# A change to a kernel

A Trainium2 kernel in raw Bass. Each change is traced through the code before it is run; then its result is given, and at the end why.

## The inputs

From the reference program:

~~~python
kernel_name = 'mk_vit_tower_cls_d1_tok_img1024_r4_31c033'
~~~

The reference program's inputs, by name, type and shape:

~~~text
x: float32 [64, 3, 96, 96]
cls_tok: float32 [1, 1, 256]
L0_tok_W: float32 [256, 768]
L0_tok_b: float32 [256]
L0_tok_pos_embd: float32 [1, 36, 256]
L0_attn_Wq: float32 [256, 256]
L0_attn_Wk: float32 [256, 256]
L0_attn_Wv: float32 [256, 256]
L0_attn_Wo: float32 [256, 256]
L0_ffn_gate_w: float32 [16, 256]
L0_ffn_gate_bias: float32 [16]
L0_ffn_w1: float32 [16, 128, 256]
L0_ffn_w2: float32 [16, 256, 128]
L0_ffn_w3: float32 [16, 128, 256]
L0_ffn_ws1: float32 [128, 256]
L0_ffn_ws2: float32 [256, 128]
L0_ffn_ws3: float32 [128, 256]
~~~

## The kernel

This version passes the check below. Parts that the changes do not touch are left out, as marked.

~~~python
from contextlib import ExitStack
import numpy as np
import concourse.bass as bass
from concourse import mybir
ALU = mybir.AluOpType
ACT = mybir.ActivationFunctionType
AX = mybir.AxisListType
F32 = mybir.dt.float32
F32R = mybir.dt.float32r
BF16 = mybir.dt.bfloat16
P = 128
B, N, D = 64, 37, 256
HEADS, HD = 16, 16
PC = 6
E, TOPK = 16, 4
GROUPS, TOPG = 4, 2
ITERS = 8
IMGS = B // ITERS
TOK = IMGS * N
TILES = -(-TOK // P)
ROWS = [min(P, TOK - P * t) for t in range(TILES)]
PAIRS = IMGS // 2
HG = 8
NE = E + 1
# ... lines 25 to 33 stand in the diff
        def sb(name, shape, dt=F32):
            return ctx.enter_context(nc.sbuf_tensor(name, shape, dt))
        wp_s = sb("wp_s", [P, PC, D])
        tab = sb("tab", [P, TILES, D])
        w_s = sb("w_s", [P, 4, 2, D])
        gate_s = sb("gate_s", [P, 2, E])
        gb_s = sb("gb_s", [P, TILES, E])
        wexp_h = sb("wexp_h", [P, NE, 6, P], F32R)
        wexp_l = sb("wexp_l", [P, NE, 6, P], F32R)
        id_s = sb("id_s", [P, P])
        idb_s = sb("idb_s", [P, N], BF16)
        causal_s = sb("causal_s", [P, HG, N], BF16)
        hmask_s = sb("hmask_s", [P, HG])
        vmask_s = sb("vmask_s", [2 * N, D])
        below_s = sb("below_s", [P, E, E])
        half_s = sb("half_s", [P, 1])
        eps_s = sb("eps_s", [P, 1])
        shared_s = sb("shared_s", [P, 1])
        x_s = sb("x_s", [P, PC, TOK])
        h_nat = sb("h_nat", [P, TILES, D])
        xn = sb("xn", [P, TILES, D])
# ... lines 55 to 61 stand in the diff
        rstd = sb("rstd", [P, 2, TILES])
        qT = sb("qT", [P, 2, IMGS, N])
        kT = sb("kT", [P, 2, IMGS, N])
        oT = qT[:].rearrange("p g m t -> p g (m t)")
# ... lines 66 to 68 left out
        ecmp = work[:, 0:2 * TILES * E * E].rearrange("p (s t e f) -> p s t e f", s=2, t=TILES, e=E)
        causal_f = work[:, 0:HG * N].rearrange("p (h k) -> p h k", h=HG)
# ... lines 71 to 73 left out
        bdv = sb("bdv", [2 * N, IMGS, D])
# ... lines 75 to 78 left out
        lg = sb("lg", [P, TILES, E])
        lg1 = sb("lg1", [P, TILES, E])
        sc = sb("sc", [P, TILES, E])
        biased = sb("biased", [P, TILES, E])
        gmax = sb("gmax", [P, TILES, GROUPS])
        gcmp = sb("gcmp", [P, 2, TILES, GROUPS, GROUPS])
        grank = sb("grank", [P, TILES, GROUPS])
        keep = sb("keep", [P, TILES, GROUPS])
        kneg = sb("kneg", [P, TILES, GROUPS])
        sm = sb("sm", [P, TILES, E])
        rank = sb("rank", [P, TILES, E])
        comb = sb("comb", [P, TILES, E])
        combT = sb("combT", [E, TOK])
# ... lines 92 to 95 left out
        g_h = sb("g_h", [P, 2, TOK], F32R)
        g_l = sb("g_l", [P, 2, TOK], F32R)
        yo = sb("yo", [P, 2, TOK])
        front = [ctx.enter_context(nc.psum_tensor(f"front{b}", [P, 512], F32)) for b in range(4)]
# ... lines 100 to 122 stand in the diff
            before = 0
            for name, n in FILL.items():
                if name == slot:
                    return range(before - 1, before - 1 + n)
                before += n
# ... lines 128 to 158 stand in the diff
            pool.memset(eps_s[:], EPS).then_inc(S["init"], 1)
            pool.memset(shared_s[:], 0.5).then_inc(S["init"], 1)
# ... lines 161 to 172 stand in the diff
                if j is not None:
                    for k in passes(slot):
                        if k + 1 < NE:
                            weigh(j, k + 1)
# ... lines 177 to 210 stand in the diff
                        split_weights(range(4 * p, min(4 * p + 4, NE)))
                    if p < PAIRS:
                        if p + 1 < PAIRS:
# ... lines 214 to 220 stand in the diff
                    experts(j, f"att{p}b")
                experts(j, "wo")
                rstds(i, 1, "h2_agg", "h2_var", "h2_rstd")
                for slot in ("norm2", "turn2", "route0", "route1", "route2"):
                    experts(j, slot)
            iteration(0, None)
            with pool.Fori(1, ITERS) as i:
                iteration(i, i - 1)
            for slot in FILL:
                experts(ITERS - 1, slot)
        @block.scalar
        def _(act):
            act.dma_start(x_s[:], xT[0]).then_inc(S["x_in"], 16)
            def experts(j, slot):
# ... lines 235 to 283 stand in the diff
                                ACT.Copy).then_inc(S["pt_ok"], 1)
                    experts(j, f"att{p}b")
# ... lines 286 to 310 stand in the diff
            with act.Fori(1, ITERS - 1) as i:
                iteration(i, i - 1, True)
            iteration(ITERS - 1, ITERS - 2, False)
            for slot in FILL:
                experts(ITERS - 1, slot)
            act.wait_ge(S["yo_ok"], ITERS)
            act.dma_start(out[:, :, (ITERS - 1) * TOK:ITERS * TOK], yo[:]).then_inc(S["stored"], 16)
            act.wait_ge(S["stored"], 16 * ITERS)
# ... lines 319 to 393 stand in the diff
                        hmask_s[:, None, :, None].to_broadcast([P, 2, HG, N]),
                        ALU.mult).then_inc(S["bdk0"], 1)
                heads_apart(0)
# ... lines 397 to 411 stand in the diff
                                front[g][0:SPAN, 0:HG * N].rearrange("p (h k) -> p h k", h=HG),
                                nmax[0:SPAN, p % 2, HG * g:HG * g + HG, None].to_broadcast([SPAN, HG, N]), ALU.add)
                        a.then_inc(S["s_sub"], 1)
                        if p + 1 < PAIRS:
# ... lines 416 to 479 stand in the diff
                iteration(i, i - 1)
            for slot in FILL:
# ... lines 482 to 487 stand in the diff
                pe.matmul(o, stat_h, mov_h, start=first, stop=False)
                pe.matmul(o, stat_h, mov_l, start=False, stop=False)
# ... lines 490 to 504 stand in the diff
                m.then_inc(S["y_ps"], 1)
            def experts(j, slot):
                if j is None:
# ... lines 508 to 566 stand in the diff
                                pe.matmul(o, idb_s[:], causal_s[:].rearrange("k h q -> k (h q)"),
                                          start=True, stop=False)
                                m = pe.matmul(o, qT[:, g, 2 * p + im], bdk[:, g, im], start=False, stop=True)
                        m.then_inc(S["s_ps"], 1)
# ... lines 571 to 581 stand in the diff
                                m = pe.transpose(front[2 + hf][0:2 * N, P * c:P * c + SPAN],
                                                 ex[0:SPAN, q % 2, h:h + 2].rearrange("p h k -> p (h k)"),
                                                 id_s[0:SPAN, 0:SPAN])
# ... lines 585 to 592 stand in the diff
                                    m = pe.matmul(front[2][32 * c:32 * c + 32, col:col + N],
                                                  bdv[:, 2 * q + im, P * hf + 32 * c:P * hf + 32 * c + 32],
# ... lines 595 to 634 stand in the diff
    def rows(a):
        return np.ascontiguousarray(a.reshape(-1, P, a.shape[-1]).transpose(1, 0, 2))
    def tiled(a):
        full = np.zeros((TILES * P, a.shape[-1]), a.dtype)
# ... lines 639 to 641 left out
    G = x.shape[-1] // 16
    patches = x.reshape(B, 3, G, 16, G, 16).transpose(1, 3, 5, 0, 2, 4).reshape(PC * P, B, G * G)
    xT = np.zeros((PC * P, B, N), x.dtype)
    xT[:, :, 1:] = patches
    xT = xT.reshape(PC, P, ITERS, TOK).transpose(2, 1, 0, 3)
    pos = np.concatenate([inp["cls_tok"][0], inp["L0_tok_pos_embd"][0]])
    bias = np.zeros((N, D), x.dtype)
    bias[1:] = inp["L0_tok_b"]
    wqkvo = np.stack([rows(inp["L0_attn_" + n]) for n in ("Wq", "Wk", "Wv", "Wo")], axis=1)
# ... lines 651 to 653 left out
    up = np.stack([w1, w3], axis=1).reshape(NE, 2, P, 2, P).transpose(4, 0, 1, 3, 2).reshape(P, NE, 4, P)
    down = w2.transpose(2, 0, 1).reshape(P, NE, 2, P)
    ch = np.arange(D)
    causal = np.where(np.arange(N)[None, :] > np.arange(P)[:, None], NEG, 0.0)
    causal[N:] = 0.0
    return {
        "xT": xT, "wpT": rows(inp["L0_tok_W"].T), "pos": tiled(np.tile(pos, (IMGS, 1))),
        "bias": tiled(np.tile(bias, (IMGS, 1))), "wqkvo": wqkvo, "gateT": rows(inp["L0_ffn_gate_w"].T),
        "gbias": np.broadcast_to(inp["L0_ffn_gate_bias"], (P, TILES, E)), "wexp": np.concatenate([up, down], axis=2),
        "ident": np.eye(P, dtype=np.float32),
        "causal": np.repeat(causal[:, None], HG, axis=1).astype(np.float32),
        "hmask": (np.arange(P)[:, None] // HD == np.arange(HG)).astype(np.float32),
        "vmask": (np.arange(2 * N)[:, None] // N == ch // HD % 2).astype(np.float32),
        "below": np.broadcast_to(np.tri(E, k=-1, dtype=np.float32), (P, E, E)),
    }
def kernel(**inputs):
# ... lines 670 to 674 left out
    for name, a in laid.items():
        a = np.ascontiguousarray(a)
        arrays[f"in_{name}_dram"] = a
        args.append(nc.dram_tensor(f"in_{name}_dram", a.shape, mybir.dt.from_np(a.dtype), kind="ExternalInput").ap())
    args.append(nc.dram_tensor("out_dram", (P, 2, B * N), F32, kind="ExternalOutput").ap())
    args.append(nc.dram_tensor("token_weights", (ITERS, E, TOK), F32, kind="Internal").ap())
# ... lines 681 to 683 left out
    return np.ascontiguousarray(got.transpose(2, 1, 0)).reshape(B, N, D)
~~~

## The check

Each version is built for the chip and then run in the instruction-level simulator with its race detector on. The run must end, and the outputs must be finite and agree with the reference within bounds. A version can fail by a data race, a semaphore race, a deadlock, NaN or inf, wrong values, a read of memory that it has not written, or a refusal by the build. The simulator fills memory that was never written with NaN and refuses most reads of bytes that still belong to an earlier tile. The race detector takes semaphore waits and drains, with what follows from them, as order. Queue order serves between TensorE's matmuls and transposes, except in the row-tile case below; on another engine it does not order a compute instruction's write after an earlier compute instruction's read, whatever the distance. It also counts as data races, when nothing orders them, two engines on one PSUM bank and 32-partition quadrant, reads included; two matmuls from different row tiles of one tiling mode into one bank and quadrant; and two Pool instructions in which different Q7 cores both read or both write the same 16 partitions, the cores being counted from each operand's start partition. A wait on an engine's compute instruction covers its earlier compute instructions. Most reads of SBUF or PSUM bytes last written under another tensor's name are refused, padding included.

## Change 1, to the kernel above

~~~diff
--- before.py
+++ after.py
@@ -25,9 +25,9 @@
 EPS = 1e-5
 NEG = -1e30
 SPAN = 64 + N
-FILL = {"start": 1, "patch": 1, "norm1": 1, "turn1": 1, "v": 1, "att0a": 1, "att1a": 1, "att1b": 1, "att2a": 1,
-        "att2b": 1, "att3a": 1, "att3b": 1, "att4a": 1, "wo": 1, "norm2": 1, "turn2": 1, "route0": 1, "route1": 1,
-        "route2": 1}
+FILL = {"start": 1, "norm1": 1, "turn1": 1, "v": 1, "att0a": 1, "att1a": 1, "att1b": 1, "att2a": 1, "att2b": 1,
+        "att3a": 1, "att3b": 1, "att4a": 1, "att4b": 1, "wo": 1, "norm2": 1, "turn2": 1,
+        "route0": 1, "route1": 1, "route2": 1}
 assert sum(FILL.values()) == NE + 2
 def build(nc, xT, wpT, pos, bias, wqkvo, gateT, gbias, wexp, ident, causal, hmask, vmask, below, out, comb_dram):
     with ExitStack() as ctx:
@@ -55,7 +55,7 @@
         h2 = sb("h2", [P, TILES, D])
         hnT = h2[:].rearrange("p t d -> p (t d)")[:, 0:2 * TOK].rearrange("p (c t) -> p c t", c=2)
         tT = sb("tT", [P, 4, TOK])
-        hdup = tT[:].rearrange("p a t -> p (a t)").rearrange("p (c m r t) -> p c m r t", c=2, r=2, t=N)
+        v_sb = tT[:].rearrange("p a t -> p (a t)")[0:2 * N, 0:PAIRS * D].rearrange("p (m d) -> p m d", d=D)
         st = sb("st", [P, 2, TILES, 6])
         mv = sb("mv", [P, 2, TILES, 2])
         ve = sb("ve", [P, 2, TILES])
@@ -100,23 +100,20 @@
         ps_h1, ps_h3, ps_y0, ps_y1 = (ctx.enter_context(nc.psum_tensor(n, [P, 512], F32))
                                       for n in ("ps_h1", "ps_h3", "ps_y0", "ps_y1"))
         names = """x_in w_in raw_in0 raw_in1 raw_h raw_l tab_sum init
-        dup_ok patched h_ok h_stat h_agg h_var h_rstd xn_ok xT_ps hnT_ok qk_ps qk_ok v_ps bdv_ok
+        banks_zero wp_in table_in v_ok v_in patched h_ok h_stat h_agg h_var h_rstd xn_ok xT_ps hnT_ok qk_ps qk_ok v_ps bdv_ok
         bdk0 bdk1 s_ps s_max s_sub s_exp s_sum s_inv s_norm pt_ps pt_ok o_ps o_ok
         wo_ps h2_ok h2_stat h2_agg h2_var h2_rstd x2_ok t2_ps t2_ok xh_ok xl_ok h2T_ok lg_ps lg_exp
         route_step comb_ok ct_ps ct_ok cb_stored cb_in0 cb_in1
         up_ps th_ok s1_ok u_ok g_ok gh_ok gl_ok y_ps yo_ok yo_free stored""".split()
         S = {n: ctx.enter_context(nc.semaphore(n)) for n in names}
         block = ctx.enter_context(nc.Block())
-        CONST_LOADS = 11
-        INITS = 10
+        TABLE_LOADS = 3
+        CONST_LOADS = 7
+        INITS = 6
         ROUTE_STEPS = 18
+        PATCH_BANKS = (2, 3, 0)
         def tile(t):
             return slice(P * t, P * t + ROWS[t])
-        def wait(eng, name, value):
-            if not (isinstance(value, int) and value <= 0):
-                eng.wait_ge(S[name], value)
-        def settled(eng):
-            eng.wait_ge(S["w_in"], 16 * CONST_LOADS)
         def parity(buf, i):
             return buf[:, bass.ds(i % 2, 1)].rearrange("p b c t -> p (b c) t")
         def passes(slot):
@@ -128,31 +125,34 @@
             return range(0)
         @block.sync
         def _(sp):
-            for dst, src in ((wp_s[:], wpT), (tab[:], pos), (h2[:], bias), (id_s[:], ident), (w_s[:], wqkvo),
-                             (causal_f, causal), (hmask_s[:], hmask), (vmask_s[:], vmask), (gate_s[:], gateT),
+            sp.dma_start(wp_s[:], wpT).then_inc(S["wp_in"], 16)
+            for dst, src in ((tab[:], pos), (h2[:], bias), (id_s[:], ident)):
+                sp.dma_start(dst, src).then_inc(S["table_in"], 16)
+            for dst, src in ((w_s[:], wqkvo), (causal_f, causal), (hmask_s[:], hmask), (vmask_s[:], vmask), (gate_s[:], gateT),
                              (gb_s[:], gbias), (below_s[:], below)):
                 sp.dma_start(dst, src).then_inc(S["w_in"], 16)
             for e in range(NE):
-                wait(sp, "raw_l", e - 1)
+                if e >= 2:
+                    sp.wait_ge(S["raw_l"], e - 1)
                 sp.dma_start(raw[:, e % 2], wexp[:, e]).then_inc(S[f"raw_in{e % 2}"], 16)
-            def weights_rows(i):
-                wait(sp, "ct_ok", i + 1)
+            def weights_rows(i, first):
+                sp.wait_ge(S["ct_ok"], i + 1)
                 sp.dma_start(comb_dram[bass.ds(i, 1)].rearrange("i e t -> (i e) t"), combT[:]) \
                     .then_inc(S["cb_stored"], 16)
-                wait(sp, "cb_stored", (i + 1) * 16)
+                sp.wait_ge(S["cb_stored"], (i + 1) * 16)
                 for q in range(E // 2):
                     if q >= 2:
-                        wait(sp, "g_ok", i * NE + 2 * q - 1)
-                    else:
-                        wait(sp, "g_ok", (i - 1) * NE + NE - 2 + 2 * q)
+                        sp.wait_ge(S["g_ok"], i * NE + 2 * q - 1)
+                    elif not first:
+                        sp.wait_ge(S["g_ok"], (i - 1) * NE + NE - 2 + 2 * q)
                     src = comb_dram[bass.ds(i, 1), 2 * q:2 * q + 2].rearrange("i e t -> i (e t)")
                     sp.dma_start(cb[:, q % 2].rearrange("p e t -> p (e t)"), src.to_broadcast([P, 2 * TOK])) \
                         .then_inc(S[f"cb_in{q % 2}"], 16)
-            weights_rows(0)
+            weights_rows(0, True)
             with sp.Fori(1, ITERS) as i:
-                weights_rows(i)
+                weights_rows(i, False)
             for slot in range(2):
-                wait(sp, f"cb_in{slot}", 16 * ITERS * E // 4)
+                sp.wait_ge(S[f"cb_in{slot}"], 16 * ITERS * E // 4)
         @block.gpsimd
         def _(pool):
             pool.memset(half_s[:], -0.5).then_inc(S["init"], 1)
@@ -161,12 +161,12 @@
             pool.wait_ge(S["init"], INITS)
             pool.wait_ge(S["w_in"], 16 * CONST_LOADS)
             def weigh(j, k):
-                wait(pool, "u_ok", j * NE + k + 1)
+                pool.wait_ge(S["u_ok"], j * NE + k + 1)
                 if k >= 1:
                     q = (k - 1) // 2
-                    wait(pool, f"cb_in{q % 2}", 16 * (j * (E // 4) + q // 2 + 1))
+                    pool.wait_ge(S[f"cb_in{q % 2}"], 16 * (j * (E // 4) + q // 2 + 1))
                 if k >= 1:
-                    wait(pool, "gl_ok", j * NE + k)
+                    pool.wait_ge(S["gl_ok"], j * NE + k)
                 weights = cb[:, (k - 1) // 2 % 2, (k - 1) % 2] if k else shared_s[:].to_broadcast([P, TOK])
                 pool.tensor_tensor(gs, us, weights, ALU.mult).then_inc(S["g_ok"], 1)
             def experts(j, slot):
@@ -177,34 +177,38 @@
             def rstds(i, which, agg, var, done):
                 for t in range(TILES):
                     r = ROWS[t]
-                    wait(pool, agg, i * TILES + t + 1)
+                    pool.wait_ge(S[agg], i * TILES + t + 1)
                     pool.tensor_tensor(ve[0:r, which, t:t + 1], mv[0:r, which, t, 1:2], eps_s[0:r],
                                        ALU.add).then_inc(S[var], 1)
-                    wait(pool, var, i * TILES + t + 1)
+                    pool.wait_ge(S[var], i * TILES + t + 1)
                     pool.tensor_tensor(rstd[0:r, which, t:t + 1], ve[0:r, which, t:t + 1], half_s[0:r],
                                        ALU.pow).then_inc(S[done], 1)
             def split_weights(es):
                 for e in es:
-                    wait(pool, "raw_h", e + 1)
+                    pool.wait_ge(S["raw_h"], e + 1)
                     pool.tensor_tensor(wexp_l[:, e], raw[:, e % 2], wexp_h[:, e].bitcast(F32),
                                        ALU.subtract).then_inc(S["raw_l"], 1)
             def iteration(i, j):
                 experts(j, "start")
-                experts(j, "patch")
                 rstds(i, 0, "h_agg", "h_var", "h_rstd")
                 for slot in ("norm1", "turn1"):
                     experts(j, slot)
                 def heads_apart(p):
                     if p == 0:
-                        wait(pool, "qk_ok", i * 4 + 4)
+                        pool.wait_ge(S["qk_ok"], i * 4 + 4)
                     else:
-                        wait(pool, "s_ps", i * PAIRS + p)
+                        pool.wait_ge(S["s_ps"], i * PAIRS + p)
                     pool.tensor_tensor(
                         bdk[:, 1].rearrange("p m (h k) -> p m h k", h=HG),
                         kT[:, 1, 2 * p:2 * p + 2, None, :].to_broadcast([P, 2, HG, N]),
                         hmask_s[:, None, :, None].to_broadcast([P, 2, HG, N]),
                         ALU.mult).then_inc(S["bdk1"], 1)
                 heads_apart(0)
+                pool.wait_ge(S["v_in"], (i + 1) * 64)
+                for m in range(0, IMGS, 2):
+                    pool.tensor_tensor(bdv[:, m:m + 2], bdv[:, m:m + 2],
+                                       vmask_s[:, None, :].to_broadcast([2 * N, 2, D]),
+                                       ALU.mult).then_inc(S["bdv_ok"], 1)
                 experts(j, "v")
                 for p in range(PAIRS + 1):
                     if j is None:
@@ -214,7 +218,7 @@
                             heads_apart(p + 1)
                     experts(j, f"att{p}a")
                     if p < PAIRS:
-                        wait(pool, "s_inv", i * PAIRS + p + 1)
+                        pool.wait_ge(S["s_inv"], i * PAIRS + p + 1)
                         pool.tensor_tensor(ex[0:SPAN, p % 2], ex[0:SPAN, p % 2],
                                            rinv[0:SPAN, p % 2, :, None].to_broadcast([SPAN, HEADS, N]),
                                            ALU.mult).then_inc(S["s_norm"], 1)
@@ -235,49 +239,57 @@
                 if j is not None:
                     for k in passes(slot):
                         if 0 <= k < NE:
-                            wait(act, "g_ok", j * NE + k + 1)
+                            act.wait_ge(S["g_ok"], j * NE + k + 1)
                             if k >= 2:
-                                wait(act, "y_ps", j * NE + k - 1)
+                                act.wait_ge(S["y_ps"], j * NE + k - 1)
                             act.activation(g_h[:, k % 2], gs, ACT.Copy).then_inc(S["gh_ok"], 1)
                         if k + 1 < NE:
-                            wait(act, "up_ps", j * NE + k + 2)
+                            act.wait_ge(S["up_ps"], j * NE + k + 2)
                             if k >= 0:
-                                wait(act, "s1_ok", j * NE + k + 1)
+                                act.wait_ge(S["s1_ok"], j * NE + k + 1)
                             act.activation(th, ps_h1[:, 0:TOK], ACT.Tanh, scale=0.5).then_inc(S["th_ok"], 1)
             def split_weights(es):
                 for e in es:
                     act.wait_ge(S[f"raw_in{e % 2}"], 16 * (e // 2 + 1))
                     act.activation(wexp_h[:, e], raw[:, e % 2], ACT.Copy).then_inc(S["raw_h"], 1)
             def iteration(i, j, more):
+                if more:
+                    act.wait_ge(S["patched"], (i + 1) * TILES)
+                    act.dma_start(x_s[:], xT[bass.ds(i + 1, 1)].rearrange("i p c t -> p (i c) t")) \
+                        .then_inc(S["x_in"], 16)
                 experts(j, "start")
-                experts(j, "patch")
                 experts(j, "norm1")
                 for t in range(TILES):
-                    wait(act, "xT_ps", i * TILES + t + 1)
+                    act.wait_ge(S["xT_ps"], i * TILES + t + 1)
                     act.activation(hnT[:, :, tile(t)],
                                    front[2 + t % 2][:, 0:2 * P].rearrange("p (c t) -> p c t", c=2)[:, :, 0:ROWS[t]],
                                    ACT.Copy).then_inc(S["hnT_ok"], 1)
-                if more:
-                    act.dma_start(x_s[:], xT[bass.ds(i + 1, 1)].rearrange("i p c t -> p (i c) t")) \
-                        .then_inc(S["x_in"], 16)
                 experts(j, "turn1")
                 for n in range(4):
                     g, is_k = divmod(n, 2)
-                    wait(act, "qk_ps", i * 4 + n + 1)
+                    act.wait_ge(S["qk_ps"], i * 4 + n + 1)
                     act.activation((kT if is_k else qT)[:, g], front[n][:, 0:TOK].rearrange("p (m t) -> p m t", t=N),
                                    ACT.Copy, scale=1.0 if is_k else HD ** -0.5).then_inc(S["qk_ok"], 1)
+                for p in range(PAIRS):
+                    act.wait_ge(S["v_ps"], i * PAIRS + p + 1)
+                    act.activation(v_sb[:, p], front[p][0:2 * N, 0:D], ACT.Copy).then_inc(S["v_ok"], 1)
+                act.wait_ge(S["v_ok"], (i + 1) * PAIRS)
+                for r in range(2):
+                    for im in range(2):
+                        act.dma_start(bdv[N * r:N * r + N].rearrange("t (p m) d -> t p m d", m=2)[:, :, im],
+                                      v_sb[N * im:N * im + N]).then_inc(S["v_in"], 16)
                 experts(j, "v")
                 for p in range(PAIRS + 1):
                     if j is None:
                         split_weights(range(4 * p, min(4 * p + 4, NE)))
                     if p < PAIRS:
-                        wait(act, "s_sub", i * PAIRS + p + 1)
+                        act.wait_ge(S["s_sub"], i * PAIRS + p + 1)
                         act.activation(ex[0:SPAN, p % 2], ex[0:SPAN, p % 2], ACT.Exp).then_inc(S["s_exp"], 1)
                     experts(j, f"att{p}a")
                     if p >= 1:
                         q = p - 1
                         for hf in range(2):
-                            wait(act, "pt_ps", (i * PAIRS + q) * 2 + hf + 1)
+                            act.wait_ge(S["pt_ps"], (i * PAIRS + q) * 2 + hf + 1)
                             act.activation(
                                 ptT[:, 4 * hf:4 * hf + 4],
                                 front[2 + hf][0:2 * N, :].rearrange("p (c m t) -> p c m t", c=4, m=2)[:, :, :, 0:N],
@@ -286,25 +298,25 @@
                 experts(j, "wo")
                 experts(j, "norm2")
                 for t in range(TILES):
-                    wait(act, "t2_ps", i * TILES + t + 1)
+                    act.wait_ge(S["t2_ps"], i * TILES + t + 1)
                     act.activation(tT[:, :, tile(t)],
                                    front[2 + t % 2][:].rearrange("p (c t) -> p c t", c=4)[:, :, 0:ROWS[t]],
                                    ACT.Copy).then_inc(S["t2_ok"], 1)
-                settled(act)
-                wait(act, "t2_ok", (i + 1) * TILES)
+                act.wait_ge(S["w_in"], 16 * CONST_LOADS)
+                act.wait_ge(S["t2_ok"], (i + 1) * TILES)
                 act.activation(parity(x_h, i), tT[:, 2:4], ACT.Copy).then_inc(S["xh_ok"], 1)
                 experts(j, "turn2")
-                wait(act, "lg_ps", i + 1)
+                act.wait_ge(S["lg_ps"], i + 1)
                 act.activation(lg[:], front[0][:, 0:TILES * E].rearrange("p (t e) -> p t e", e=E), ACT.Exp,
                                scale=-1.0).then_inc(S["lg_exp"], 1)
                 for slot in ("route0", "route1", "route2"):
                     experts(j, slot)
                 if j is not None:
-                    wait(act, "yo_ok", j + 1)
+                    act.wait_ge(S["yo_ok"], j + 1)
                     act.dma_start(out[:, :, bass.ds(j * TOK, TOK)], yo[:]).then_inc(S["stored"], 16)
-                    wait(act, "stored", (j + 1) * 16)
+                    act.wait_ge(S["stored"], (j + 1) * 16)
                     act.sem_inc(S["yo_free"], 1)
-                wait(act, "ct_ps", i + 1)
+                act.wait_ge(S["ct_ps"], i + 1)
                 act.activation(combT[:], front[1][0:E, 0:TOK], ACT.Copy).then_inc(S["ct_ok"], 1)
             act.sem_inc(S["yo_free"], 1)
             iteration(0, None, True)
@@ -319,75 +331,66 @@
         @block.vector
         def _(dve):
             for b in front:
-                dve.memset(b[:], 0.0).then_inc(S["init"], 1)
+                dve.memset(b[:], 0.0).then_inc(S["banks_zero"], 1)
             dve.memset(xn[:], 0.0).then_inc(S["init"], 1)
+            dve.wait_ge(S["table_in"], 16 * TABLE_LOADS)
+            dve.tensor_tensor(tab[:], tab[:], h2[:], ALU.add).then_inc(S["tab_sum"], 1)
             dve.wait_ge(S["w_in"], 16 * CONST_LOADS)
             dve.tensor_copy(idb_s[:], id_s[:, 0:N]).then_inc(S["init"], 1)
             dve.tensor_copy(causal_s[:], causal_f).then_inc(S["init"], 1)
-            dve.tensor_tensor(tab[:], tab[:], h2[:], ALU.add).then_inc(S["tab_sum"], 1)
             dve.wait_ge(S["tab_sum"], 1)
             def experts(j, slot):
                 if j is None:
                     return
                 for k in passes(slot):
                     if 0 <= k < NE:
-                        wait(dve, "gh_ok", j * NE + k + 1)
+                        dve.wait_ge(S["gh_ok"], j * NE + k + 1)
                         if k >= 2:
-                            wait(dve, "y_ps", j * NE + k - 1)
+                            dve.wait_ge(S["y_ps"], j * NE + k - 1)
                         dve.tensor_tensor(g_l[:, k % 2], gs, g_h[:, k % 2].bitcast(F32),
                                           ALU.subtract).then_inc(S["gl_ok"], 1)
                     if k + 1 < NE:
-                        wait(dve, "th_ok", j * NE + k + 2)
+                        dve.wait_ge(S["th_ok"], j * NE + k + 2)
                         dve.scalar_tensor_tensor(s1, th, 1.0, ps_h1[:, 0:TOK], ALU.add,
                                                  ALU.mult).then_inc(S["s1_ok"], 1)
-                        wait(dve, "s1_ok", j * NE + k + 2)
+                        dve.wait_ge(S["s1_ok"], j * NE + k + 2)
                         if k >= 0:
-                            wait(dve, "g_ok", j * NE + k + 1)
+                            dve.wait_ge(S["g_ok"], j * NE + k + 1)
                         dve.tensor_tensor(us, s1, ps_h3[:, 0:TOK],
                                           ALU.mult).then_inc(S["u_ok"], 1)
                 if slot == "route2":
-                    wait(dve, "y_ps", (j + 1) * NE)
-                    wait(dve, "yo_free", j + 1)
+                    dve.wait_ge(S["y_ps"], (j + 1) * NE)
+                    dve.wait_ge(S["yo_free"], j + 1)
                     res = parity(h2T, j)
                     dve.tensor_tensor(yo[:, 0], ps_y0[:, 0:TOK], res[:, 0], ALU.add)
                     dve.tensor_tensor(yo[:, 1], ps_y1[:, 0:TOK], res[:, 1], ALU.add).then_inc(S["yo_ok"], 1)
             def iteration(i, j):
-                def layernorm(which, ps, other, res, pre, done, gap):
+                def layernorm(which, banks, ps, other, res, pre, done):
                     for t in range(TILES):
                         r = ROWS[t]
-                        if t == 2 and gap:
-                            experts(j, gap)
-                        wait(dve, ps, i * TILES + t + 1)
-                        dve.tensor_tensor(res[0:r, t], front[t % 2][0:r, 0:D], other[0:r, t],
+                        dve.wait_ge(S[ps], i * TILES + t + 1)
+                        dve.tensor_tensor(res[0:r, t], front[banks[t]][0:r, 0:D], other[0:r, t],
                                           ALU.add).then_inc(S[pre + "_ok"], 1)
-                        wait(dve, pre + "_ok", i * TILES + t + 1)
+                        dve.wait_ge(S[pre + "_ok"], i * TILES + t + 1)
                         dve.bn_stats(st[0:r, which, t], res[0:r, t]).then_inc(S[pre + "_stat"], 1)
-                        settled(dve)
-                        wait(dve, pre + "_stat", i * TILES + t + 1)
+                        dve.wait_ge(S["w_in"], 16 * CONST_LOADS)
+                        dve.wait_ge(S[pre + "_stat"], i * TILES + t + 1)
                         dve.bn_aggr(mv[0:r, which, t], st[0:r, which, t]).then_inc(S[pre + "_agg"], 1)
                     for t in range(TILES):
                         r = ROWS[t]
-                        wait(dve, pre + "_agg", i * TILES + t + 1)
-                        wait(dve, pre + "_rstd", i * TILES + t + 1)
+                        dve.wait_ge(S[pre + "_agg"], i * TILES + t + 1)
+                        dve.wait_ge(S[pre + "_rstd"], i * TILES + t + 1)
                         dve.tensor_scalar(xn[0:r, t], res[0:r, t], mv[0:r, which, t, 0:1],
                                           rstd[0:r, which, t:t + 1], ALU.subtract, ALU.mult).then_inc(S[done], 1)
                 experts(j, "start")
-                layernorm(0, "patched", tab, h_nat, "h", "xn_ok", "patch")
+                layernorm(0, PATCH_BANKS, "patched", tab, h_nat, "h", "xn_ok")
                 experts(j, "norm1")
                 experts(j, "turn1")
-                wait(dve, "hnT_ok", (i + 1) * TILES)
-                for c in range(2):
-                    dve.tensor_copy(hdup[:, c], hnT[:, c].rearrange("p (m t) -> p m t", t=N)[:, :, None, :]
-                                    .to_broadcast([P, IMGS, 2, N])).then_inc(S["dup_ok"], 1)
-                for m in range(IMGS):
-                    wait(dve, "v_ps", i * IMGS + m + 1)
-                    dve.tensor_tensor(bdv[:, m], front[m % 4][0:2 * N, 0:D], vmask_s[:],
-                                      ALU.mult).then_inc(S["bdv_ok"], 1)
                 def heads_apart(p):
                     if p == 0:
-                        wait(dve, "qk_ok", i * 4 + 4)
+                        dve.wait_ge(S["qk_ok"], i * 4 + 4)
                     if p >= 1:
-                        wait(dve, "s_ps", i * PAIRS + p)
+                        dve.wait_ge(S["s_ps"], i * PAIRS + p)
                     dve.tensor_tensor(
                         bdk[:, 0].rearrange("p m (h k) -> p m h k", h=HG),
                         kT[:, 0, 2 * p:2 * p + 2, None, :].to_broadcast([P, 2, HG, N]),
@@ -397,15 +400,15 @@
                 experts(j, "v")
                 for p in range(PAIRS + 1):
                     if p < PAIRS:
-                        wait(dve, "s_ps", i * PAIRS + p + 1)
+                        dve.wait_ge(S["s_ps"], i * PAIRS + p + 1)
                         for g in range(2):
                             a = dve.tensor_reduce(nmax[0:SPAN, p % 2, HG * g:HG * g + HG],
                                                   front[g][0:SPAN, 0:HG * N].rearrange("p (h k) -> p h k", h=HG),
                                                   AX.X, ALU.max, negate=True)
                         a.then_inc(S["s_max"], 1)
-                        wait(dve, "s_max", i * PAIRS + p + 1)
+                        dve.wait_ge(S["s_max"], i * PAIRS + p + 1)
                         if p >= 2:
-                            wait(dve, "pt_ps", (i * PAIRS + p - 1) * 2)
+                            dve.wait_ge(S["pt_ps"], (i * PAIRS + p - 1) * 2)
                         for g in range(2):
                             a = dve.tensor_tensor(
                                 ex[0:SPAN, p % 2, HG * g:HG * g + HG],
@@ -416,64 +419,80 @@
                             heads_apart(p + 1)
                     experts(j, f"att{p}a")
                     if p < PAIRS:
-                        wait(dve, "s_exp", i * PAIRS + p + 1)
+                        dve.wait_ge(S["s_exp"], i * PAIRS + p + 1)
                         dve.tensor_reduce(rsum[0:SPAN, p % 2], ex[0:SPAN, p % 2], AX.X,
                                           ALU.add).then_inc(S["s_sum"], 1)
-                        wait(dve, "s_sum", i * PAIRS + p + 1)
+                        dve.wait_ge(S["s_sum"], i * PAIRS + p + 1)
                         dve.reciprocal(rinv[0:SPAN, p % 2], rsum[0:SPAN, p % 2]).then_inc(S["s_inv"], 1)
                     experts(j, f"att{p}b")
                     if p >= 1:
                         q = p - 1
-                        wait(dve, "o_ps", i * PAIRS + q + 1)
+                        dve.wait_ge(S["o_ps"], i * PAIRS + q + 1)
                         dve.tensor_copy(oT[:, :, 2 * N * q:2 * N * (q + 1)],
                                         front[2][:, 0:4 * N].rearrange("p (g t) -> p g t", g=2)) \
                             .then_inc(S["o_ok"], 1)
                 experts(j, "wo")
-                layernorm(1, "wo_ps", h_nat, h2, "h2", "x2_ok", None)
+                layernorm(1, (0, 1, 0), "wo_ps", h_nat, h2, "h2", "x2_ok")
                 experts(j, "norm2")
-                settled(dve)
-                wait(dve, "t2_ok", (i + 1) * TILES)
+                dve.wait_ge(S["w_in"], 16 * CONST_LOADS)
+                dve.wait_ge(S["t2_ok"], (i + 1) * TILES)
                 dve.tensor_copy(parity(h2T, i), tT[:, 0:2]).then_inc(S["h2T_ok"], 1)
-                wait(dve, "xh_ok", i + 1)
+                dve.wait_ge(S["xh_ok"], i + 1)
                 dve.tensor_tensor(parity(x_l, i), tT[:, 2:4], parity(x_h, i).bitcast(F32),
                                   ALU.subtract).then_inc(S["xl_ok"], 1)
                 experts(j, "turn2")
-                steps = 0
-                def step(ins):
-                    nonlocal steps
-                    steps += 1
-                    ins.then_inc(S["route_step"], 1)
-                    wait(dve, "route_step", i * ROUTE_STEPS + steps)
-                wait(dve, "lg_exp", i + 1)
-                step(dve.tensor_scalar(lg1[:], lg[:], 1.0, None, ALU.add))
-                step(dve.reciprocal(sc[:], lg1[:]))
-                step(dve.tensor_tensor(biased[:], sc[:], gb_s[:], ALU.add))
+                r = i * ROUTE_STEPS
+                dve.wait_ge(S["lg_exp"], i + 1)
+                dve.tensor_scalar(lg1[:], lg[:], 1.0, None, ALU.add).then_inc(S["route_step"], 1)
+                dve.wait_ge(S["route_step"], r + 1)
+                dve.reciprocal(sc[:], lg1[:]).then_inc(S["route_step"], 1)
+                dve.wait_ge(S["route_step"], r + 2)
+                dve.tensor_tensor(biased[:], sc[:], gb_s[:], ALU.add).then_inc(S["route_step"], 1)
+                dve.wait_ge(S["route_step"], r + 3)
                 by_group = biased[:].rearrange("p t (g k) -> p (t g) k", g=GROUPS)
-                step(dve.tensor_reduce(gmax[:].rearrange("p t g -> p (t g)"), by_group, AX.X, ALU.max))
-                def ranks(val, n, gt, eq, res):
-                    mine = val[:, :, :, None].to_broadcast([P, TILES, n, n])
-                    other = val[:, :, None, :].to_broadcast([P, TILES, n, n])
-                    lower = below_s[:, None, 0:n, 0:n].to_broadcast([P, TILES, n, n])
-                    dve.tensor_tensor(gt, other, mine, ALU.is_gt)
-                    step(dve.tensor_tensor(eq, other, mine, ALU.is_equal))
-                    step(dve.tensor_tensor(eq, eq, lower, ALU.mult))
-                    step(dve.tensor_tensor(gt, gt, eq, ALU.add))
-                    step(dve.tensor_reduce(res, gt, AX.X, ALU.add))
-                ranks(gmax, GROUPS, gcmp[:, 0], gcmp[:, 1], grank[:])
+                dve.tensor_reduce(gmax[:].rearrange("p t g -> p (t g)"), by_group, AX.X, ALU.max).then_inc(S["route_step"], 1)
+                dve.wait_ge(S["route_step"], r + 4)
+                mine = gmax[:, :, :, None].to_broadcast([P, TILES, GROUPS, GROUPS])
+                other = gmax[:, :, None, :].to_broadcast([P, TILES, GROUPS, GROUPS])
+                lower = below_s[:, None, 0:GROUPS, 0:GROUPS].to_broadcast([P, TILES, GROUPS, GROUPS])
+                dve.tensor_tensor(gcmp[:, 0], other, mine, ALU.is_gt)
+                dve.tensor_tensor(gcmp[:, 1], other, mine, ALU.is_equal).then_inc(S["route_step"], 1)
+                dve.wait_ge(S["route_step"], r + 5)
+                dve.tensor_tensor(gcmp[:, 1], gcmp[:, 1], lower, ALU.mult).then_inc(S["route_step"], 1)
+                dve.wait_ge(S["route_step"], r + 6)
+                dve.tensor_tensor(gcmp[:, 0], gcmp[:, 0], gcmp[:, 1], ALU.add).then_inc(S["route_step"], 1)
+                dve.wait_ge(S["route_step"], r + 7)
+                dve.tensor_reduce(grank[:], gcmp[:, 0], AX.X, ALU.add).then_inc(S["route_step"], 1)
+                dve.wait_ge(S["route_step"], r + 8)
                 experts(j, "route0")
-                step(dve.tensor_scalar(keep[:], grank[:], float(TOPG), None, ALU.is_lt))
-                step(dve.tensor_scalar(kneg[:], keep[:], -1.0, -NEG, ALU.add, ALU.mult))
+                dve.tensor_scalar(keep[:], grank[:], float(TOPG), None, ALU.is_lt).then_inc(S["route_step"], 1)
+                dve.wait_ge(S["route_step"], r + 9)
+                dve.tensor_scalar(kneg[:], keep[:], -1.0, -NEG, ALU.add, ALU.mult).then_inc(S["route_step"], 1)
+                dve.wait_ge(S["route_step"], r + 10)
                 masked = sm[:].rearrange("p t (g k) -> p (t g) k", g=GROUPS)
                 shape = [P, TILES * GROUPS, E // GROUPS]
-                step(dve.tensor_tensor(masked, by_group,
-                                       keep[:].rearrange("p t g -> p (t g)")[:, :, None].to_broadcast(shape), ALU.mult))
-                step(dve.tensor_tensor(masked, masked,
-                                       kneg[:].rearrange("p t g -> p (t g)")[:, :, None].to_broadcast(shape), ALU.add))
+                dve.tensor_tensor(masked, by_group,
+                                  keep[:].rearrange("p t g -> p (t g)")[:, :, None].to_broadcast(shape), ALU.mult).then_inc(S["route_step"], 1)
+                dve.wait_ge(S["route_step"], r + 11)
+                dve.tensor_tensor(masked, masked,
+                                  kneg[:].rearrange("p t g -> p (t g)")[:, :, None].to_broadcast(shape), ALU.add).then_inc(S["route_step"], 1)
+                dve.wait_ge(S["route_step"], r + 12)
                 experts(j, "route1")
-                ranks(sm, E, ecmp[:, 0], ecmp[:, 1], rank[:])
-                step(dve.tensor_scalar(rank[:], rank[:], float(TOPK), 0.5, ALU.is_lt, ALU.mult))
-                step(dve.tensor_tensor(comb[:], rank[:], sc[:], ALU.mult))
-                assert steps == ROUTE_STEPS
+                mine = sm[:, :, :, None].to_broadcast([P, TILES, E, E])
+                other = sm[:, :, None, :].to_broadcast([P, TILES, E, E])
+                lower = below_s[:, None, 0:E, 0:E].to_broadcast([P, TILES, E, E])
+                dve.tensor_tensor(ecmp[:, 0], other, mine, ALU.is_gt)
+                dve.tensor_tensor(ecmp[:, 1], other, mine, ALU.is_equal).then_inc(S["route_step"], 1)
+                dve.wait_ge(S["route_step"], r + 13)
+                dve.tensor_tensor(ecmp[:, 1], ecmp[:, 1], lower, ALU.mult).then_inc(S["route_step"], 1)
+                dve.wait_ge(S["route_step"], r + 14)
+                dve.tensor_tensor(ecmp[:, 0], ecmp[:, 0], ecmp[:, 1], ALU.add).then_inc(S["route_step"], 1)
+                dve.wait_ge(S["route_step"], r + 15)
+                dve.tensor_reduce(rank[:], ecmp[:, 0], AX.X, ALU.add).then_inc(S["route_step"], 1)
+                dve.wait_ge(S["route_step"], r + 16)
+                dve.tensor_scalar(rank[:], rank[:], float(TOPK), 0.5, ALU.is_lt, ALU.mult).then_inc(S["route_step"], 1)
+                dve.wait_ge(S["route_step"], r + 17)
+                dve.tensor_tensor(comb[:], rank[:], sc[:], ALU.mult).then_inc(S["route_step"], 1)
                 experts(j, "route2")
             iteration(0, None)
             with dve.Fori(1, ITERS) as i:
@@ -482,6 +501,16 @@
                 experts(ITERS - 1, slot)
         @block.tensor
         def _(pe):
+            def patch(t):
+                for c in range(PC):
+                    m = pe.matmul(front[PATCH_BANKS[t]][0:ROWS[t], 0:D], x_s[:, c, tile(t)], wp_s[:, c],
+                                  start=(c == 0), stop=(c == PC - 1))
+                m.then_inc(S["patched"], 1)
+            pe.wait_ge(S["banks_zero"], len(front))
+            pe.wait_ge(S["x_in"], 16)
+            pe.wait_ge(S["wp_in"], 16)
+            for t in range(TILES):
+                patch(t)
             pe.wait_ge(S["w_in"], 16 * CONST_LOADS)
             pe.wait_ge(S["init"], INITS)
             def split_product(o, stat_h, stat_l, mov_h, mov_l, first, last):
@@ -490,15 +519,17 @@
                 return pe.matmul(o, stat_l, mov_h, start=False, stop=last)
             def up(j, k):
                 for w, o in ((0, ps_h1), (1, ps_h3)):
-                    if k >= 1:
-                        wait(pe, "u_ok" if w else "s1_ok", j * NE + k)
+                    if k >= 1 and w == 0:
+                        pe.wait_ge(S["s1_ok"], j * NE + k)
+                    if k >= 1 and w == 1:
+                        pe.wait_ge(S["u_ok"], j * NE + k)
                     for d in range(2):
                         c = 2 * w + d
                         m = split_product(o[:, 0:TOK], wexp_h[:, k, c], wexp_l[:, k, c],
                                           parity(x_h, j)[:, d], parity(x_l, j)[:, d], d == 0, d == 1)
                 m.then_inc(S["up_ps"], 1)
             def down(j, k):
-                wait(pe, "gl_ok", j * NE + k + 1)
+                pe.wait_ge(S["gl_ok"], j * NE + k + 1)
                 for d, o in ((0, ps_y0), (1, ps_y1)):
                     m = split_product(o[:, 0:TOK], wexp_h[:, k, 4 + d], wexp_l[:, k, 4 + d],
                                       g_h[:, k % 2], g_l[:, k % 2], k == 0, k == NE - 1)
@@ -508,59 +539,46 @@
                     return
                 for k in passes(slot):
                     if k == -1:
-                        wait(pe, "xl_ok", j + 1)
+                        pe.wait_ge(S["xl_ok"], j + 1)
                     if k + 1 < NE:
                         up(j, k + 1)
                     if 1 <= k <= NE:
                         down(j, k - 1)
-            def iteration(i, j):
+            def iteration(i, j, more):
                 experts(j, "start")
-                wait(pe, "x_in", i * 16 + 16)
-                for t in range(TILES):
-                    if t == 1:
-                        wait(pe, "ct_ok", i)
-                    if t == 2:
-                        experts(j, "patch")
-                        wait(pe, "h_ok", i * TILES + t - 1)
-                    for c in range(PC):
-                        m = pe.matmul(front[t % 2][0:ROWS[t], 0:D], x_s[:, c, tile(t)], wp_s[:, c],
-                                      start=(c == 0), stop=(c == PC - 1))
-                    m.then_inc(S["patched"], 1)
                 experts(j, "norm1")
                 for t in range(TILES):
-                    wait(pe, "xn_ok", i * TILES + t + 1)
+                    pe.wait_ge(S["xn_ok"], i * TILES + t + 1)
                     if t >= 2:
-                        wait(pe, "hnT_ok", i * TILES + t - 1)
+                        pe.wait_ge(S["hnT_ok"], i * TILES + t - 1)
                     for c in range(2):
                         m = pe.transpose(front[2 + t % 2][:, P * c:P * c + P], xn[:, t, P * c:P * c + P], id_s[:])
                     m.then_inc(S["xT_ps"], 1)
                 experts(j, "turn1")
-                wait(pe, "hnT_ok", (i + 1) * TILES)
+                pe.wait_ge(S["hnT_ok"], (i + 1) * TILES)
                 for n in range(4):
                     g, is_k = divmod(n, 2)
+                    if n == 1 and j is not None:
+                        pe.wait_ge(S["ct_ok"], i)
                     for c in range(2):
                         m = pe.matmul(front[n][:, 0:TOK], w_s[:, is_k, c, P * g:P * g + P], hnT[:, c],
                                       start=(c == 0), stop=(c == 1))
                     m.then_inc(S["qk_ps"], 1)
-                wait(pe, "dup_ok", (i + 1) * 2)
-                for im in range(IMGS):
-                    if im < 4:
-                        wait(pe, "qk_ok", i * 4 + im + 1)
-                    else:
-                        wait(pe, "bdv_ok", i * IMGS + im - 3)
+                for p in range(PAIRS):
+                    pe.wait_ge(S["qk_ok"], i * 4 + p + 1)
                     for c in range(2):
-                        m = pe.matmul(front[im % 4][0:2 * N, 0:D], hdup[:, c, im].rearrange("p r t -> p (r t)"),
-                                      w_s[:, 2, c], start=(c == 0), stop=(c == 1))
+                        m = pe.matmul(front[p][0:2 * N, 0:D], hnT[:, c, 2 * N * p:2 * N * (p + 1)], w_s[:, 2, c],
+                                      start=(c == 0), stop=(c == 1))
                     m.then_inc(S["v_ps"], 1)
                 experts(j, "v")
                 for p in range(PAIRS + 1):
                     if p < PAIRS:
-                        wait(pe, "bdk0", i * PAIRS + p + 1)
-                        wait(pe, "bdk1", i * PAIRS + p + 1)
+                        pe.wait_ge(S["bdk0"], i * PAIRS + p + 1)
+                        pe.wait_ge(S["bdk1"], i * PAIRS + p + 1)
                         if p == 0:
-                            wait(pe, "bdv_ok", i * IMGS + 6)
+                            pe.wait_ge(S["v_ok"], (i + 1) * PAIRS)
                         else:
-                            wait(pe, "s_sub", i * PAIRS + p)
+                            pe.wait_ge(S["s_sub"], i * PAIRS + p)
                         for g in range(2):
                             for im in range(2):
                                 o = front[g][64 * im:64 * im + N, 0:HG * N]
@@ -571,11 +589,9 @@
                     experts(j, f"att{p}a")
                     if p >= 1:
                         q = p - 1
-                        wait(pe, "s_norm", i * PAIRS + q + 1)
-                        if q == 0:
-                            wait(pe, "bdv_ok", i * IMGS + IMGS)
-                        else:
-                            wait(pe, "o_ok", i * PAIRS + q)
+                        pe.wait_ge(S["s_norm"], i * PAIRS + q + 1)
+                        if q >= 1:
+                            pe.wait_ge(S["o_ok"], i * PAIRS + q)
                         for hf in range(2):
                             for c in range(4):
                                 h = 8 * hf + 2 * c
@@ -585,8 +601,9 @@
                             m.then_inc(S["pt_ps"], 1)
                     experts(j, f"att{p}b")
                     if p >= 1:
+                        pe.wait_ge(S["bdv_ok"], i * PAIRS + q + 1)
                         for hf in range(2):
-                            wait(pe, "pt_ok", (i * PAIRS + q) * 2 + hf + 1)
+                            pe.wait_ge(S["pt_ok"], (i * PAIRS + q) * 2 + hf + 1)
                             for im in range(2):
                                 for c in range(4):
                                     col = 2 * N * hf + N * im
@@ -595,40 +612,50 @@
                                                   ptT[:, 4 * hf + c, im], start=True, stop=True)
                         m.then_inc(S["o_ps"], 1)
                 experts(j, "wo")
-                wait(pe, "o_ok", (i + 1) * PAIRS)
+                pe.wait_ge(S["o_ok"], (i + 1) * PAIRS)
                 for t in range(TILES):
                     if t >= 2:
-                        wait(pe, "h2_ok", i * TILES + t - 1)
+                        pe.wait_ge(S["h2_ok"], i * TILES + t - 1)
                     for c in range(2):
                         m = pe.matmul(front[t % 2][0:ROWS[t], 0:D], oT[:, c, tile(t)], w_s[:, 3, c],
                                       start=(c == 0), stop=(c == 1))
                     m.then_inc(S["wo_ps"], 1)
                 experts(j, "norm2")
                 for t in range(TILES):
-                    wait(pe, "x2_ok", i * TILES + t + 1)
+                    pe.wait_ge(S["x2_ok"], i * TILES + t + 1)
                     if t >= 2:
-                        wait(pe, "t2_ok", i * TILES + t - 1)
+                        pe.wait_ge(S["t2_ok"], i * TILES + t - 1)
                     for c in range(4):
                         src = h2 if c < 2 else xn
                         m = pe.transpose(front[2 + t % 2][:, P * c:P * c + P], src[:, t, P * (c % 2):P * (c % 2) + P],
                                          id_s[:])
                     m.then_inc(S["t2_ps"], 1)
                 experts(j, "turn2")
-                wait(pe, "t2_ok", (i + 1) * TILES)
+                pe.wait_ge(S["t2_ok"], (i + 1) * TILES)
                 for t in range(TILES):
                     for c in range(2):
                         m = pe.matmul(front[0][0:ROWS[t], E * t:E * t + E], tT[:, 2 + c, tile(t)], gate_s[:, c],
                                       start=(c == 0), stop=(c == 1))
                 m.then_inc(S["lg_ps"], 1)
-                for slot in ("route0", "route1", "route2"):
-                    experts(j, slot)
-                wait(pe, "route_step", (i + 1) * ROUTE_STEPS)
+                if more:
+                    pe.wait_ge(S["x_in"], (i + 2) * 16)
+                    patch(0)
+                experts(j, "route0")
+                if more:
+                    patch(1)
+                experts(j, "route1")
+                if more:
+                    pe.wait_ge(S["lg_exp"], i + 1)
+                    patch(2)
+                experts(j, "route2")
+                pe.wait_ge(S["route_step"], (i + 1) * ROUTE_STEPS)
                 for t in range(TILES):
                     m = pe.transpose(front[1][0:E, tile(t)], comb[0:ROWS[t], t], id_s[0:ROWS[t], 0:ROWS[t]])
                 m.then_inc(S["ct_ps"], 1)
-            iteration(0, None)
-            with pe.Fori(1, ITERS) as i:
-                iteration(i, i - 1)
+            iteration(0, None, True)
+            with pe.Fori(1, ITERS - 1) as i:
+                iteration(i, i - 1, True)
+            iteration(ITERS - 1, ITERS - 2, False)
             for slot in FILL:
                 experts(ITERS - 1, slot)
 def _lay_out(inp):
~~~

### Trace

1. The hunks, in order.
 - FILL drops "patch" and adds "att4b"; the count stays 19 = NE + 2.
 - `hdup` is replaced by `v_sb`, a view of tT: partitions 0:74, 4*256 columns.
 - Semaphores: banks_zero, wp_in, table_in, v_ok and v_in are new, dup_ok goes. CONST_LOADS is 7, INITS 6, TABLE_LOADS 3, PATCH_BANKS (2,3,0).
 - sync: loads are split over three semaphores; guards are written out.
 - Pool: masks bdv in place after v_in.
 - ACT: x_s prefetch moves to the iteration's start; it copies V from PSUM to v_sb and issues four DMAs into bdv.
 - DVE: memsets count on banks_zero, the table sum moves earlier, layernorm takes banks, routing is unrolled.
 - PE: patch matmuls move into the previous iteration's routing; V is computed per pair.

2. Constants. sync issues wp (wp_in 16), three table loads (48), then w, causal, hmask, vmask, gate, gb, below: 7 loads. INITS: before 10 = 4 bank memsets + xn + idb + causal + 3 Pool memsets. Now 6 = xn, idb, causal, half, eps, shared. Counts agree. id_s is now under table_in; idb_s copies it on DVE, which waited table_in 48. PE transposes read id_s after `init` 6, which includes idb_s, completed after DVE's table_in wait. Closed. eps and half: Pool waits init itself.

3. FILL slots: passes runs from -1 to 17 in order; every engine calls att{p}b for p = 0..4, so att4b runs on Pool, ACT, DVE and PE. att0b is not in FILL; passes gives range(0). "patch" is called nowhere. Order start, norm1, turn1, v, att..., wo, norm2, turn2, route0..2 is kept on each engine.

4. tT lifetime. TOK=296, tT has 4*296=1184 columns; v_sb needs 4*256=1024. Fits. tT is read by xh (ACT), h2T and xl (DVE), gate matmuls (PE) in iteration i-1. v_sb is written by ACT in i after v_ps, whose PE chain follows hnT_ok and qk. Is DVE's xl read of tT before the ACT write? ACT waited lg_ps i, and lg_exp, route_step on DVE after; ct_ps waits route_step, and DVE's route steps follow xl on DVE; ACT waits ct_ps. Completed waits cover earlier instructions. Closed. Next, tT writes by t2 copies after DMA reads of v_sb: ACT waits t2_ps, which follows x2_ok, wo, o_ok, o_ps, bdv_ok, Pool's v_in (i+1)*64. Closed. Partition 0:74 is written by v_sb and read 0:37 and 37:74.

5. V matmul: hnT[:, c, 74p:74p+74], M = 74, output front[p][0:74, 0:256]. Waits qk_ok 4i+p+1, so bank p is evacuated. hnT is a slice of h2; tile sizes 128,128,40 cover it. v_sb[:, p] rows 0:37 are image 2p, rows 37:74 image 2p+1.

6. The DMA: destination `bdv[N*r:N*r+N].rearrange("t (p m) d -> t p m d", m=2)[:, :, im]` is [37, 4, 256], source v_sb[37 im: +37] of [37,4,256]. Image 2p+im receives both r copies. SBUF-to-SBUF, HWDGE, one dtype, partition on dim 0. Correct: bdv rows r*37+t, image. vmask zeroes channels by r. ACT waits v_ok (i+1)*4 first. The four DMAs share v_in, but Pool waits the full 64 per iteration; the next four are issued only after later waits, so no mixing.

7. bdv reuse: DMA in i+1 overwrites bdv last read by PE o matmuls in i; ACT reaches it after v_ps, which PE issues after; o_ps was waited by DVE, o_ok by PE. Closed. Pool's writes to bdv in i precede via bdv_ok, waited by PE. bdv_ok: 4 per iteration (m = 0,2,4,6), PE waits i*4+q+1. Pool's mask operands: bdv [74,2,256], vmask broadcast, in place, start 0. Each Pool op touches separate images. Pool cores: same partitions by the same core. Fine.

8. Pool ordering versus deadlock: Pool waits v_in after heads_apart(0), before experts "v". ACT before the V copy runs experts "turn1", which needs Pool's g_ok from norm1, issued earlier by Pool. Closed. PE's p = 0 scores need bdk1 and v_ok; no cycle. Would weigh's g_ok in "v" hold anything back? ACT's experts "v" only follows the DMA issue.

9. Front banks at scores: banks 0 and 1 are written after v_ok 4(i+1), so V copies are done. pt transposes use banks 2,3 after s_norm; those banks were V banks read by ACT before v_ok. For q=0 pt: bank 2,3 readers all covered by v_ok. o matmul writes bank 2 after pt_ok. Does it fence the bank 3 pt reading? It writes bank 2 only; hf=0 waits pt_ok for bank 2.

10. Patch prefetch. patch(0) to bank 2 after the logits: previous bank 2 reader is ACT's t2 copy of tile 2 (t%2=0), fenced by t2_ok (i+1)*3. patch(1) to bank 3: t2 tile 1, fenced. patch(2) to bank 0 after lg_exp i+1: the logits read is finished. Layernorm 0 reads banks 2,3,0 for t=0,1,2. Then ct transposes go to bank 1: last reader is DVE h2_ok of tile 1, fenced by x2_ok. Next iteration's norm1 transposes write bank 2 (t=0) after xn_ok 1, and bank 3. xn_ok follows all three h_ok on DVE. Bank 2 read finished. qk n=0 writes bank 0: hnT_ok to xn_ok to h_ok. n=1 writes bank 1: ct_ok i waited. Closed. In the first iteration, patch waits banks_zero 4, x_in 16, wp_in 16.

11. x_s prefetch: ACT in i waits patched (i+1)*3, then loads x(i+1). Patched for i occurs in i-1's routing; for i=0, before. PE waits x_in (i+2)*16. `more` matches: ACT issues i=0..6, PE patches at i=0..6 after x_in 32..128. patched totals 24; DVE waits 3i+t+1. Prefetch in iteration i waits full patched, so WAR closed. Does patch inside routing wait on anything circular? x_in needs patched (i+1)*3, already made. Closed.

12. h_nat: layernorm 0 in i+1 writes h_nat last read by layernorm 1 on DVE in i; h2_ok waited on DVE. xn written by layernorm 0 in i+1: PE reads of xn by t2 finished before t2_ps. hnT (h2) ACT write in i+1 against PE transposes and DVE reads of h2 in i: covered by t2_ps. Layernorm 1 writes h2 while PE's V matmul reads hnT: covered through wo_ps. First iteration: h2 holds bias, read by the tab sum; ACT's hnT write follows xn_ok. DVE's h2 reader is fenced by tab_sum 1.

13. causal_f and ecmp sit in `work`; sync writes causal_f, DVE copies it with w_in 112. Moved table sum precedes `w_in`, with its three loads awaited at 48. The lines aliasing `work` further are left out. st under "h" waits unchanged. `mv` read by Pool against bn_aggr of the next iteration: xn_ok chain holds, rstd on Pool precedes.

14. cb waits: q<2 and first skips the wait; formerly (i-1)*17+15+q at i=0 was negative and skipped. raw_l: e>=2 waits e-1; formerly e=0,1 gave -1, 0, skipped. Pool's weigh at constants is always ≥ 1. ACT guards k>=2 give y_ps ≥ 1. In PE, ct_ok i at n==1 is guarded by j. `wait` with a loop value always waited; equal.

15. Removed h_ok wait on PE for patch tile 2 is replaced by its own bank 0. The layernorm-1 banks (0,1,0) keep t%2. Wo bank 0 in i: previous reader is DVE s_sub and bank 1; o_ok follows on DVE. Route counts: 1,2,3,4,(5..8),9..12,13..18 = 18. Route's is_gt without increment is followed by is_equal's wait, which covers it. ps_h names are untouched.

16. PSUM sharing by rows: patch tile 2 writes bank 0 rows 0:40 after logits; no other engine is on bank 0 during it since lg_exp is awaited. ACT reads bank 1 for combT after ct_ps, while PE's next writes to bank 1 wait ct_ok. After the first iteration, DVE reading bank 2 in layernorm 0 overlaps PE only on ps_* banks during experts. Closed.

17. Operand check: DVE runs the table sum with both inputs starting at partition 0. DMA source starts at partition 37, legal for DMA; ACT reads front[p][0:74] at partition 0. The V matmul's 74 columns are one column tile. The remaining semaphore `init` is incremented by DVE and Pool with waits only at the total. Semaphore count grows by four net of about 75. Space shrinks or holds, as v_sb is a view. The riskiest access is the four DMAs into bdv, fenced by v_ok before, v_in 64 after, and o_ok for reuse; nothing found stands open, so the forecast is that this version passes.

Verdict before the run: it passes the check (chance of passing: 82 in 100).

### Result

The version passed the check.

## Why change 1 passed

A near version failed with a semaphore race:

~~~text
SemaphoreRace: PE (I-1947) waits for semaphore $107 init >= 5, which can be met by Pool (I-200) (incremented it to 1), Pool (I-201) (incremented it to 2), DVE (I-1201) (incremented it to 3), Pool (I-202) (incremented it to 4), DVE (I-1202) (incremented it to 5) and also by DVE (I-1201) (incremented it to 3), DVE (I-1202) (incremented it to 5), DVE (I-1203) (incremented it to 6), DVE (I-1204) (incremented it to 7), DVE (I-1205) (incremented it to 8): on hardware the wait may pass after either.
~~~

From that version to this one:

~~~diff
--- before.py
+++ after.py
@@ -101,5 +101,5 @@
                                       for n in ("ps_h1", "ps_h3", "ps_y0", "ps_y1"))
         names = """x_in w_in raw_in0 raw_in1 raw_h raw_l tab_sum init
-        wp_in table_in v_ok v_in patched h_ok h_stat h_agg h_var h_rstd xn_ok xT_ps hnT_ok qk_ps qk_ok v_ps bdv_ok
+        banks_zero wp_in table_in v_ok v_in patched h_ok h_stat h_agg h_var h_rstd xn_ok xT_ps hnT_ok qk_ps qk_ok v_ps bdv_ok
         bdk0 bdk1 s_ps s_max s_sub s_exp s_sum s_inv s_norm pt_ps pt_ok o_ps o_ok
         wo_ps h2_ok h2_stat h2_agg h2_var h2_rstd x2_ok t2_ps t2_ok xh_ok xl_ok h2T_ok lg_ps lg_exp
@@ -110,5 +110,5 @@
         TABLE_LOADS = 3
         CONST_LOADS = 7
-        INITS = 10
+        INITS = 6
         ROUTE_STEPS = 18
         PATCH_BANKS = (2, 3, 0)
@@ -332,5 +332,5 @@
         def _(dve):
             for b in front:
-                dve.memset(b[:], 0.0).then_inc(S["init"], 1)
+                dve.memset(b[:], 0.0).then_inc(S["banks_zero"], 1)
             dve.memset(xn[:], 0.0).then_inc(S["init"], 1)
             dve.wait_ge(S["table_in"], 16 * TABLE_LOADS)
@@ -507,5 +507,5 @@
                                   start=(c == 0), stop=(c == PC - 1))
                 m.then_inc(S["patched"], 1)
-            pe.wait_ge(S["init"], 5)
+            pe.wait_ge(S["banks_zero"], len(front))
             pe.wait_ge(S["x_in"], 16)
             pe.wait_ge(S["wp_in"], 16)
~~~

The place most easily broken is the start of the tensor block. The first `patch(t)` matmuls now run before the full `init` wait, so they need their own proof that the four DVE memsets of `front` are done.

`pe.wait_ge(S["banks_zero"], len(front))` gives it. Only `dve.memset(b[:], 0.0)` increments `banks_zero`, once per bank, so the value 4 has one meaning: all four memsets have completed.

The near version counted those memsets on `init` and waited `pe.wait_ge(S["init"], 5)`. Pool's memsets of `half_s`, `eps_s` and `shared_s` increment the same semaphore. The message shows 5 reached by three Pool and two DVE increments, or by five DVE increments. By DVE's program order the first mix likely covers only two banks, so a matmul could meet a bank still being zeroed.

The rule behind the message, where every increment adds 1 as here: an increment that a `wait_ge` does not count must be ordered after the wait or after the increments that it counts. The remaining `init` waits ask for `INITS = 6`, the whole total (`xn`, `idb_s`, `causal_s` and three Pool memsets), so only one set meets them. In the kernel before the change, waits printed on `init` asked for all 10.

On a chip. No chip run of this version is shown, and a pass in the simulator leaves that open.

The trace in hindsight. The forecast was right. Steps 2 and 10 decided it: the recount of `init` to 6, and "patch waits banks_zero 4"; step 17 adds that `init` is waited "only at the total". Neither compares this with a partial count on a shared semaphore.
Step 17's "Semaphore count grows by four net" holds: banks_zero, wp_in, table_in, v_ok and v_in come in and dup_ok goes, five less one, which is four; its "about 75" is loose, since the printed names number 71.
Step 14 is false in "(i-1)*17+15+q at i=0 was negative": the old value was `(i - 1) * NE + NE - 2 + 2 * q`, which at i = 0 is -2 for q = 0 and 0 for q = 1; both were skipped, so its conclusion holds.
Step 13 rested on left-out lines for `work`. The pass settles that doubt for the simulator only.

To carry over. When work is moved ahead of a full initialisation wait, check that its earlier, smaller wait sits on a semaphore that only the needed instructions increment, or asks for the total of a shared one, or that every increment it does not count is ordered after the wait or after the increments it counts.
